# A change to a kernel

A Trainium2 kernel in raw Bass. Each change is traced through the code before it is run; then its result is given, and at the end why.

## The inputs

From the reference program:

~~~python
kernel_name = 'mk_audio_tower_d1_tok_audfeat4096_r4_b67b80'
~~~

The reference program's inputs, by name, type and shape:

~~~text
x: float32 [32, 256, 256]
L0_tok_W_proj: float32 [1024, 1024]
L0_tok_b_proj: float32 [1024]
L0_tok_ln_g: float32 [1024]
L0_tok_ln_b: float32 [1024]
L0_tok_W_wgen: float32 [1024, 40]
L0_tok_b_wgen: float32 [40]
L0_tok_W_ff: float32 [1024, 1024]
L0_tok_b_ff: float32 [1024]
L0_attn_w_qkv: float32 [1536, 1024]
L0_attn_b_qkv: float32 [1536]
L0_attn_w_o: float32 [1024, 512]
L0_attn_b_o: float32 [1024]
L0_ffn_up: float32 [16, 64, 256]
L0_ffn_down: float32 [16, 256, 64]
L0_ffn_perm: int32 [1024]
~~~

## The kernel

This version passes the check below. Parts that the changes do not touch are left out, as marked.

~~~python
import concourse.bass as bass
from concourse import mybir
from contextlib import ExitStack
BATCH, FRAMES, CHANNELS, STRIDE = 32, 256, 256, 4
SEQ = FRAMES // STRIDE
D = CHANNELS * STRIDE
TOKENS = BATCH * SEQ
P = 128
KB = D // P
N = 512
CH = TOKENS // N
TILES = N // P
TAPS, CONV_HEADS = 5, 8
LOGITS = TAPS * CONV_HEADS
PART = 512
HEAD = 64
PAIRS = PART // P
FF_HEADS, FF_IN, FF_MID = 16, 64, 256
FFB = 2 * FF_MID // P
# ... lines 20 to 22 left out
B_PROJ, LN_G, LN_B, B_FF, B_O, B_Q, B_K, B_V = 0, 8, 16, 24, 32, 40, 44, 48
VECS = 52
BAND = P * (P + 1)
UNITS = TILES * CONV_HEADS
def audio_tower(nc, x_t, w_proj, w_ff, w_gen, w_qkv_t, w_o_t, up, down, vecs, b_gen, perm, *outs):
    F32, F32R, I32, U8 = mybir.dt.float32, mybir.dt.float32r, mybir.dt.int32, mybir.dt.uint8
    ALU, ACT, AX = mybir.AluOpType, mybir.ActivationFunctionType, mybir.AxisListType
    h0_s = nc.dram_tensor("h0_s", [CH, P, KB * N], F32, kind="Internal").ap()
# ... lines 31 to 37 stand in the diff
        base = (nc.sbuf_base + 63) // 64 * 64
        def place(name, shape, dt, at):
            return nc.alloc_sbuf_tensor_at(name, shape, dt, offset=base + at)
        def sem(name):
            return ctx.enter_context(nc.semaphore(name))
        KIB = 1024
        R1, R2, CONST = 0, 64 * KIB, 128 * KIB
        STAGE = CONST + 7 * KIB
        LNT = STAGE + 8 * KIB
        E = LNT + 10 * KIB
        ident = place("ident", [P, P], F32, CONST)
        mean_w = place("mean_w", [P, P], F32, CONST + 512)
        negs = place("negs", [P, P], F32, CONST + 1024)
        vec = place("vec", [P, VECS], F32, CONST + 1536)
        bgen = place("bgen", [P, LOGITS], F32, CONST + 1792)
        valid = place("valid", [P, TAPS], F32, CONST + 1984)
        eps = place("eps", [P, 1], F32, CONST + 2016)
        rows = place("rows", [P, KB], I32, CONST + 2048)
# ... lines 56 to 69 left out
        vacc = place("vacc", [P, N], F32, LNT + 6 * KIB)
        rstd = place("rstd", [P, N], F32, LNT + 8 * KIB)
# ... lines 72 to 78 left out
        mean_t = place("mean_t", [P, N], F32, E + 52 * KIB)
# ... lines 80 to 90 left out
        ar_h = place("ar_h", [P, 2, N], F32R, E + 8 * KIB)
        ar_l = place("ar_l", [P, 2, N], F32R, E + 12 * KIB)
        band = place("band", [P, UNITS, P], F32, E + 16 * KIB)
        yr_h = place("yr_h", [P, 2, N], F32R, E + 32 * KIB)
        yr_l = place("yr_l", [P, 2, N], F32R, E + 36 * KIB)
        lg = place("lg", [LOGITS, N], F32, E + 40 * KIB)
        mt = place("mt", [P, N], F32, E + 42 * KIB)
# ... lines 98 to 112 stand in the diff
        qk_l = place("qk_l", [P, 2, N], F32R, E + 36 * KIB)
        pr = place("pr", [P, 2, N], F32, E + 40 * KIB)
# ... lines 115 to 137 stand in the diff
        masks_ok = sem("masks_ok")
        stage_ld = [sem(f"stage_ld{i}") for i in range(4)]
        w_hi = sem("w_hi")
        w_lo_v = sem("w_lo_v")
        w_lo_g = sem("w_lo_g")
        wg_ok = sem("wg_ok")
        zero_ok, band_zeroed = sem("zero_ok"), sem("band_zeroed")
        a_ld = [sem(f"a_ld{k}") for k in range(KB)]
        a_hi, a_lo, a_used, a_mm, a_ev = (sem(s) for s in ("a_hi", "a_lo", "a_used", "a_mm", "a_ev"))
        a_st = [sem(f"a_st{g}") for g in range(2)]
        ln_pool, ln_mean, ln_d, ln_sq, ln_var, ln_std, ln_rstd = (
            sem(s) for s in ("ln_pool", "ln_mean", "ln_d", "ln_sq", "ln_var", "ln_std", "ln_rstd"))
        st_copied, st_st = sem("st_copied"), sem("st_st")
        b_ld, y_cent = sem("b_ld"), sem("y_cent")
        y_scaled, y_b, yr_hi, yr_lo, yr_used, lg_ev, lgt_mm = (
            sem(s) for s in ("y_scaled", "y_b", "yr_hi", "yr_lo", "yr_used", "lg_ev", "lgt_mm"))
        sm5, exp5, skewed, band_ld = (sem(s) for s in ("sm5", "exp5", "skewed", "band_ld"))
        yt_mm, at_mm, yt_hi, ar_hi, yt_lo, ar_lo = (
            sem(s) for s in ("yt_mm", "at_mm", "yt_hi", "ar_hi", "yt_lo", "ar_lo"))
        cv_mm, cv_hi, cv_lo, ff_mm, ff_ev, ff_add = (
            sem(s) for s in ("cv_mm", "cv_hi", "cv_lo", "ff_mm", "ff_ev", "ff_add"))
        res_ld = [sem(f"res_ld{i}") for i in range(2)]
        fo_st = [sem(f"fo_st{i}") for i in range(2)]
        c_ld, xc_sc, xc_hi, xc_lo, xc_used = (sem(s) for s in ("c_ld", "xc_sc", "xc_hi", "xc_lo", "xc_used"))
        v_mm, v_hi, v_lo, qk_mm, qk_hi, qk_lo = (
            sem(s) for s in ("v_mm", "v_hi", "v_lo", "qk_mm", "qk_hi", "qk_lo"))
        s_mm, s_masked, s_max, s_sub, s_exp, s_sum, s_rec, s_norm = (
            sem(s) for s in ("s_mm", "s_masked", "s_max", "s_sub", "s_exp", "s_sum", "s_rec", "s_norm"))
        pt_mm, pt_hi, pt_lo, pv_mm, vo_ev, vo_st = (
# ... lines 167 to 174 stand in the diff
        def since(e, s, c, per, k):
            if isinstance(c, int):
                if c * per + k > 0:
                    e.wait_ge(s, c * per + k)
            else:
                e.wait_ge(s, c * per + k)
        def chunks(e, first, last, body):
            body(first)
            if last - first > 1:
                with e.Fori(first + 1, last) as c:
                    body(c)
# ... lines 186 to 190 left out
        def weight_units():
            units = []
            for half in range(2):
                for k in range(KB):
                    cols = slice(half * N, half * N + N)
                    units.append((w_proj[k * P:(k + 1) * P, cols], wp_h[:, k, cols], wp_l[:, k, cols], "v"))
            for half in range(2):
                for k in range(KB):
                    cols = slice(half * N, half * N + N)
# ... lines 200 to 217 left out
        U_PROJ, U_FF, U_V, U_Q, U_K, U_O, U_UP, U_DN, U_END = 0, 16, 32, 40, 48, 56, 64, 68, 72
        lo_before = [[sum(1 for u in units[:n] if u[3] == who) for n in range(len(units) + 1)] for who in "vg"]
        def wait_units(e, upto):
            if lo_before[0][upto]:
                e.wait_ge(w_lo_v, lo_before[0][upto])
            if lo_before[1][upto]:
                e.wait_ge(w_lo_g, lo_before[1][upto])
        def unit_load(e, u):
            if u >= 4:
                who = 0 if units[u - 4][3] == "v" else 1
                e.wait_ge((w_lo_v, w_lo_g)[who], lo_before[who][u - 3])
            src = units[u][0]
            if u >= U_DN:
                for i in range(4):
                    e.dma_start(stage[:, u % 4, i * P:(i + 1) * P].rearrange("p (b d) -> p b d", b=2),
                                src[:, i]).then_inc(stage_ld[u % 4], 16)
            else:
                dst = stage[:, u % 4, :]
                if u >= U_UP:
                    for i in range(2):
                        for s in range(2):
                            e.dma_start(stage[64 * s:64 * s + 64, u % 4, i * FF_MID:(i + 1) * FF_MID],
                                        up[4 * (u - U_UP) + 2 * i + s]).then_inc(stage_ld[u % 4], 16)
                else:
                    e.dma_start(dst, src).then_inc(stage_ld[u % 4], 16)
# ... lines 243 to 257 left out
        def unit_hi(act, u):
            act.wait_ge(stage_ld[u % 4], slot_count(u))
            for i, (st, h, _) in enumerate(unit_views(u)):
                ins = act.activation(h, st, ACT.Copy)
            ins.then_inc(w_hi, 1)
# ... lines 263 to 269 left out
        def split3(pe, o, w_hl, x_hl, start, stop):
            (wh, wl), (xh, xl) = w_hl, x_hl
            pe.matmul(o, wh, xh, start=start, stop=False)
            pe.matmul(o, wh, xl, start=False, stop=False)
            return pe.matmul(o, wl, xh, start=False, stop=stop)
        def ln_sum_pool(g, L, blk):
            g.tensor_tensor(acc[:, :], blk(0), blk(1), ALU.add).then_inc(ln_pool, 1)
            for k in range(2, KB):
                since(g, ln_pool, L, 14, k - 1)
                g.tensor_tensor(acc[:, :], acc[:, :], blk(k), ALU.add).then_inc(ln_pool, 1)
        def ln_mean_pe(pe, L):
            since(pe, ln_pool, L, 14, 7)
            since(pe, ln_std, L - 1, 1, 1)
            pe.matmul(bank[LN_BANK][:, :], mean_w[:, :], acc[:, :], start=True, stop=True).then_inc(ln_mean, 1)
# ... lines 284 to 287 left out
        def ln_square_act(act, L, k, d):
            since(act, ln_d, L, 8, k + 1)
            if k >= 2:
                since(act, ln_pool, L, 14, 7 + max(1, k - 2))
            act.activation(sq[:, k % 2, :], d, ACT.Square).then_inc(ln_sq, 1)
        def ln_var_pool(g, L):
            for k in range(1, KB):
                since(g, ln_sq, L, 8, k + 1)
                if k == 1:
                    g.tensor_tensor(vacc[:, :], sq[:, 0, :], sq[:, 1, :], ALU.add).then_inc(ln_pool, 1)
                else:
                    since(g, ln_pool, L, 14, 7 + k - 1)
                    g.tensor_tensor(vacc[:, :], vacc[:, :], sq[:, k % 2, :], ALU.add).then_inc(ln_pool, 1)
        def ln_var_pe(pe, L):
            since(pe, ln_pool, L, 14, 14)
            since(pe, ln_d, L, 8, 8)
            pe.matmul(bank[LN_BANK][:, :], mean_w[:, :], vacc[:, :], start=True, stop=True).then_inc(ln_var, 1)
        def ln_std_act(act, L, last_scale):
            since(act, ln_var, L, 1, 1)
            last_scale(act)
            act.activation(rstd[:, :], bank[LN_BANK][:, :], ACT.Sqrt, bias=eps[:, 0:1]).then_inc(ln_std, 1)
        def ln_rstd_dve(v, L):
            since(v, ln_std, L, 1, 1)
            v.reciprocal(rstd[:, :], rstd[:, :]).then_inc(ln_rstd, 1)
            since(v, ln_rstd, L, 1, 1)
        def stat_sum_pool(g, L, k, blk):
            if k > 1:
                since(g, ln_pool, L, 14, k - 1)
            g.tensor_tensor(acc[:, :], blk(0) if k == 1 else acc[:, :], blk(k), ALU.add).then_inc(ln_pool, 1)
        def stat_copy_act(act, L, S):
            since(act, st_st, S - 1, 32, 32)
            since(act, ln_d, L - 1, 8, 8)
            since(act, ln_mean, L, 1, 1)
            act.activation(mean_t[:, :], bank[LN_BANK][:, :], ACT.Copy).then_inc(st_copied, 1)
        def stat_center_dve(v, L, S, k, src):
            if k == 0:
                since(v, st_copied, S, 1, 1)
            if k >= 2:
                since(v, ln_pool, L, 14, 7 + max(1, k - 2))
            v.tensor_tensor(sq[:, k % 2, :], src, mean_t[:, :], ALU.subtract).then_inc(ln_d, 1)
        def stat_square_act(act, L, k):
            since(act, ln_d, L, 8, k + 1)
            act.activation(sq[:, k % 2, :], sq[:, k % 2, :], ACT.Square).then_inc(ln_sq, 1)
# ... lines 331 to 343 stand in the diff
        block = ctx.enter_context(nc.Block())
        @block.sync
        def _(sp):
            for k in range(KB):
                unit_load(sp, U_PROJ + k)
                sp.dma_start(xs[:, k, :], x_t[k * P:(k + 1) * P, 0:N]).then_inc(a_ld[k], 16)
                if k == 3:
                    sp.dma_start(vec[:, :], vecs).then_inc(const_ld, 16)
                    sp.dma_start(bgen[:, :], b_gen.partition_broadcast(P)).then_inc(const_ld, 16)
                    sp.dma_start(rows[:, :], perm).then_inc(const_ld, 16)
            for k in range(KB):
                unit_load(sp, U_PROJ + KB + k)
            sp.wait_ge(zero_ok, 1)
            sp.dma_start(band_s.rearrange("(p n) -> p n", p=P), zero[:, :]).then_inc(band_zeroed, 16)
            for u in range(U_FF, U_FF + 4):
                unit_load(sp, u)
            def a_load(c):
# ... lines 361 to 373 stand in the diff
                             ho[:, 4 * g:4 * g + 4, :]).then_inc(a_st[g], 16)
            def b_load(n):
                if n == 0:
                    sp.wait_ge(band_zeroed, 16)
                elif n == 1:
# ... lines 379 to 383 left out
                sp.wait_ge(st_st, 32 * (n + 1))
                dst = db0 if n == 0 else db
                sp.dma_start(dst[:, :, :], h0_s[n]).then_inc(b_ld, 16)
                sp.dma_start(mt[:, :], stat_s[n, 0].partition_broadcast(P)).then_inc(b_ld, 16)
                sp.dma_start(rt[:, :], stat_s[n, 1].partition_broadcast(P)).then_inc(b_ld, 16)
            def band_skew(n):
# ... lines 390 to 393 left out
                dst = band_s.rearrange("(u n) -> u n", u=UNITS)[:, 0:P * (P + 1)]
                dst = dst.rearrange("u (t n) -> t u n", t=P)[:, :, 0:TAPS]
# ... lines 396 to 442 left out
            def c_load(n):
# ... lines 444 to 446 left out
                    sp.wait_ge(fo_st[i], 16 * 4 * (n + 1))
                sp.dma_start(dc[:, :, :], h1_s[n]).then_inc(c_ld, 16)
            sp.wait_ge(ff_mm, CH * KB)
# ... lines 450 to 494 stand in the diff
            for t, value in ((ident, 0.0), (mean_w, 1.0 / D), (eps, EPS), (valid, 1.0), (maskf, 1.0), (negs, OTHER)):
                g.memset(t[:, :], value).then_inc(masks_ok, 1)
# ... lines 497 to 527 left out
            def b_add(c, m):
                since(g, ff_ev, c, 8, m + 1)
                since(g, res_ld[m % 2], c, 64, 16 * (m // 2 + 1))
                g.tensor_tensor(fo[:, m % 2, :], fo[:, m % 2, :], res[:, m % 2, :], ALU.add).then_inc(ff_add, 1)
# ... lines 532 to 534 left out
            def c_norm(n):
                since(g, c_ld, n, 16, 16)
                ln_sum_pool(g, n + CH, lambda k: dc[:, k, :])
                ln_var_pool(g, n + CH)
            c_norm(0)
            for u in range(U_V, U_O):
                if units[u][3] == "g":
# ... lines 542 to 581 stand in the diff
            act.dma_start(wg_raw[:, :, :], w_gen.rearrange("(k p) n -> p k n", p=P)).then_inc(wg_ok, 16)
            def a_high(c, k):
# ... lines 584 to 593 left out
            def a_evac(c, ms):
                for m in ms:
# ... lines 596 to 598 left out
                    act.activation(ho[:, m, :], bank[m][:, :], ACT.Identity,
                                   bias=vec[:, B_PROJ + m:B_PROJ + m + 1]).then_inc(a_ev, 1)
# ... lines 601 to 728 left out
            def c_qk(c, m):
                for i, b0 in ((0, B_Q), (1, B_K)):
# ... lines 731 to 733 left out
                    act.activation(qk_h[:, i, :], bank[i][:, :], ACT.Identity,
                                   bias=vec[:, b0 + m:b0 + m + 1]).then_inc(qk_hi, 1)
# ... lines 736 to 740 left out
            def c_vals(c, m):
                for j in range(2):
# ... lines 743 to 746 left out
                    act.activation(vo[rowsj, :], bank[7][rowsj, :], ACT.Identity,
                                   bias=vec[rowsj, B_V + m:B_V + m + 1]).then_inc(vo_ev, 1)
# ... lines 749 to 752 left out
            for u in range(U_V, U_O):
                unit_hi(act, u)
            def c_step(c, ahead):
                for t in range(TILES):
                    since(act, v_mm, c, 4, t + 1)
                    since(act, pv_mm, c - 1, 8, 8)
# ... lines 759 to 764 stand in the diff
                if ahead:
# ... lines 766 to 771 stand in the diff
                    c_std(c + 1)
                if ahead:
                    for k in range(KB):
# ... lines 775 to 813 stand in the diff
                    since(act, g_lo, c, 32, 4 * a + i - 3)
                    act.activation(gt[:, i, :], bank[i][:, :], ACT.Gelu).then_inc(gelu_ok, 1)
# ... lines 816 to 838 stand in the diff
        def _(v):
            def a_low(c, k):
                since(v, a_hi, c, 8, k + 1)
                v.tensor_tensor(xa_l[:, k, :], xs[:, k, :], xa_h[:, k, :].bitcast(F32),
                                ALU.subtract).then_inc(a_lo, 1)
# ... lines 844 to 849 left out
            v.tensor_tensor(wg_l[:, :, :], wg_raw[:, :, :], wg_h[:, :, :].bitcast(F32), ALU.subtract).then_inc(wg_ok, 1)
# ... lines 851 to 1006 left out
            def c_step(c, ahead):
# ... lines 1008 to 1029 left out
                c_pt(c, 2)
                c_softmax_in(c, 3)
                c_softmax_out(c, 3)
# ... lines 1033 to 1094 stand in the diff
                        v.tensor_tensor(g_l[:, i, :], gt[:, i, :], g_h[:, i, :].bitcast(F32),
# ... lines 1096 to 1110 stand in the diff
                ms = A_GROUPS[g]
                if k == 0:
                    since(pe, a_ev, c - 1, 8, ms[-1] + 1)
                    if g == 2:
                        since(pe, ln_std, c - 1, 1, 1)
# ... lines 1116 to 1119 left out
                for m in ms:
                    cols = slice(m * P, (m + 1) * P)
                    mm = split3(pe, bank[m][:, :], (wp_h[:, k, cols], wp_l[:, k, cols]),
                                (xa_h[:, k, :], xa_l[:, k, :]), k == 0, k == KB - 1)
                    if k == KB - 1:
                        mm.then_inc(a_mm, 1)
                if g == 2 and k < KB - 1:
                    mm.then_inc(a_used, 1)
# ... lines 1128 to 1308 left out
            def c_mix(c, m):
                for j in range(2):
# ... lines 1311 to 1313 left out
                    for t in range(TILES):
                        cols = slice(t * P, (t + 1) * P)
                        pair = slice(m * P, (m + 1) * P)
                        mm = split3(pe, bank[7][:, cols], (v_h[:, t, pair], v_l[:, t, pair]),
                                    (pt_h[:, j, cols], pt_l[:, j, cols]), True, True)
                    mm.then_inc(pv_mm, 1)
            def c_step(c, ahead):
                c_values(c)
                c_qk(c, 0)
                c_scores(c, 0)
                if ahead:
                    ln_mean_pe(pe, c + 1 + CH)
                c_qk(c, 1)
                c_turn(c, 0)
                c_scores(c, 1)
                c_qk(c, 2)
                c_mix(c, 0)
                c_turn(c, 1)
                c_scores(c, 2)
                if ahead:
                    ln_var_pe(pe, c + 1 + CH)
                c_qk(c, 3)
                c_mix(c, 1)
                c_turn(c, 2)
                c_scores(c, 3)
                c_mix(c, 2)
                c_turn(c, 3)
                c_mix(c, 3)
            ln_mean_pe(pe, CH)
# ... lines 1343 to 1367 stand in the diff
                    since(pe, xd_lo, c, 8, a + 1)
                since(pe, gelu_ok, c, 32, 4 * a + i - 3)
                r = slice(FF_IN * j, FF_IN * (j + 1))
                cols = slice(blk * P, (blk + 1) * P)
                mm = split3(pe, bank[i][:, :], (up_h[r, a, cols], up_l[r, a, cols]),
                            (xd_h[r, a, :], xd_l[r, a, :]), True, True)
                mm.then_inc(up_mm, 1)
            def ff_down(c, a, i):
                since(pe, g_lo, c, 32, 4 * a + i + 1)
                if i == 0:
                    since(pe, d_ev, c, 8, a - 1)
                mm = split3(pe, bank[4 + a % 2][:, :], (dn_h[:, FFB * a + i, :], dn_l[:, FFB * a + i, :]),
                            (g_h[:, i, :], g_l[:, i, :]), i == 0, i == FFB - 1)
                mm.then_inc(g_used, 1)
            def d_step(c, ahead):
                for a in range(KB):
# ... lines 1384 to 1399 stand in the diff
            chunks(pe, 0, CH - 1, lambda c: d_step(c, True))
            d_step(CH - 1, False)
A_GROUPS = [(0, 1, 2), (3, 4, 5), (6, 7)]
YT_BANK, AT_BANK, CV_BANK = 0, 2, 4
# ... lines 1404 to 1409 stand in the diff
    import numpy as np
    import concourse.bacc as bacc
    from concourse.bass_utils import run_bass_kernel_spmd
    a = {k: np.asarray(v) for k, v in inputs.items()}
    def cols(v):
# ... lines 1415 to 1434 left out
        args.append(nc.dram_tensor(name, v.shape, mybir.dt.from_np(v.dtype), kind="ExternalInput").ap())
# ... lines 1436 to 1441 left out
~~~

## The check

Each version is built for the chip and then run in the instruction-level simulator with its race detector on. The run must end, and the outputs must be finite and agree with the reference within bounds. A version can fail by a data race, a semaphore race, a deadlock, NaN or inf, wrong values, a read of memory that it has not written, or a refusal by the build. The simulator fills memory that was never written with NaN and refuses most reads of bytes that still belong to an earlier tile.

## Change 1, to the kernel above

~~~diff
--- before.py
+++ after.py
@@ -31,7 +31,7 @@
     h1_s = nc.dram_tensor("h1_s", [CH, P, KB * N], F32, kind="Internal").ap()
     vals_s = nc.dram_tensor("vals_s", [CH, P, PAIRS * N], F32, kind="Internal").ap()
     h2_s = [nc.dram_tensor(f"h2_s{c}", [D, N], F32, kind="Internal").ap() for c in range(CH)]
-    stat_s = nc.dram_tensor("stat_s", [CH, 2, N], F32, kind="Internal").ap()
+    stat_s = nc.dram_tensor("stat_s", [2 * CH, 2, N], F32, kind="Internal").ap()
     band_s = nc.dram_tensor("band_s", [UNITS * BAND], F32, kind="Internal").ap()
     ctx = ExitStack()
     with ctx:
@@ -98,15 +98,15 @@
         rt = place("rt", [P, N], F32, E + 44 * KIB)
         res = place("res", [P, 2, N], F32, E + 46 * KIB)
         fo = place("fo", [P, 2, N], F32, E + 50 * KIB)
-        wq_h = place("wq_h", [P, KB, PART], F32R, R1)
-        wq_l = place("wq_l", [P, KB, PART], F32R, R1 + 16 * KIB)
+        dc = place("dc", [P, KB, N], F32, R1)
+        v_h = place("v_h", [P, TILES, PART], F32R, R1 + 16 * KIB)
+        v_l = place("v_l", [P, TILES, PART], F32R, R1 + 24 * KIB)
         wk_h = place("wk_h", [P, KB, PART], F32R, R1 + 32 * KIB)
         wk_l = place("wk_l", [P, KB, PART], F32R, R1 + 48 * KIB)
         wv_h = place("wv_h", [P, KB, PART], F32R, R2)
         wv_l = place("wv_l", [P, KB, PART], F32R, R2 + 16 * KIB)
-        dc = place("dc", [P, KB, N], F32, R2 + 32 * KIB)
-        v_h = place("v_h", [P, TILES, PART], F32R, R2 + 48 * KIB)
-        v_l = place("v_l", [P, TILES, PART], F32R, R2 + 56 * KIB)
+        wq_h = place("wq_h", [P, KB, PART], F32R, R2 + 32 * KIB)
+        wq_l = place("wq_l", [P, KB, PART], F32R, R2 + 48 * KIB)
         xc_h = place("xc_h", [P, KB, N], F32R, E)
         xc_l = place("xc_l", [P, KB, N], F32R, E + 16 * KIB)
         qk_h = place("qk_h", [P, 2, N], F32R, E + 32 * KIB)
@@ -115,23 +115,25 @@
         pt_h = place("pt_h", [P, 2, N], F32R, E + 44 * KIB)
         pt_l = place("pt_l", [P, 2, N], F32R, E + 48 * KIB)
         vo = place("vo", [P, N], F32, E + 52 * KIB)
-        wo_h = place("wo_h", [P, PAIRS, D], F32R, R1)
-        wo_l = place("wo_l", [P, PAIRS, D], F32R, R1 + 16 * KIB)
-        vs = place("vs", [P, PAIRS, N], F32, E)
-        vs_h = place("vs_h", [P, PAIRS, N], F32R, E + 8 * KIB)
-        vs_l = place("vs_l", [P, PAIRS, N], F32R, E + 16 * KIB)
-        h2 = place("h2", [P, KB, N], F32, E + 24 * KIB)
-        up_h = place("up_h", [P, KB, FF_MID], F32R, R2)
-        up_l = place("up_l", [P, KB, FF_MID], F32R, R2 + 8 * KIB)
-        dn_h = place("dn_h", [P, KB * FFB, P], F32R, R2 + 16 * KIB)
-        dn_l = place("dn_l", [P, KB * FFB, P], F32R, R2 + 32 * KIB)
-        hg = place("hg", [P, 2 * KB, N], F32, R1)
-        dd = place("dd", [P, KB, N], F32, R1 + 32 * KIB)
-        gt = place("gt", [P, FFB, N], F32, R1 + 48 * KIB)
-        g_h = place("g_h", [P, FFB, N], F32R, R1 + 56 * KIB)
-        g_l = place("g_l", [P, FFB, N], F32R, R2 + 48 * KIB)
+        wo_h = place("wo_h", [P, PAIRS, D], F32R, R2)
+        wo_l = place("wo_l", [P, PAIRS, D], F32R, R2 + 16 * KIB)
+        vs_h = place("vs_h", [P, PAIRS, N], F32R, R1)
+        vs_l = place("vs_l", [P, PAIRS, N], F32R, R1 + 8 * KIB)
+        vs = place("vs", [P, PAIRS, N], F32, E + 16 * KIB)
+        h2 = [place(f"h2_{i}", [P, KB, N], F32, E + 32 * i * KIB) for i in range(2)]
+        up_h = place("up_h", [P, KB, FF_MID], F32R, R1 + 16 * KIB)
+        up_l = place("up_l", [P, KB, FF_MID], F32R, R1 + 24 * KIB)
+        dn_h = place("dn_h", [P, KB * FFB, P], F32R, R1 + 32 * KIB)
+        dn_l = place("dn_l", [P, KB * FFB, P], F32R, R1 + 48 * KIB)
+        gt = place("gt", [P, FFB, N], F32, R2)
+        g_h = place("g_h", [P, FFB, N], F32R, R2 + 8 * KIB)
+        g_l = place("g_l", [P, FFB, N], F32R, R1)
+        hg = place("hg", [P, 2 * KB, N], F32, R2 + 16 * KIB)
+        dd = place("dd", [P, KB, N], F32, R2 + 48 * KIB)
         xd_h = place("xd_h", [P, KB, N], F32R, E)
         xd_l = place("xd_l", [P, KB, N], F32R, E + 16 * KIB)
+        mtd = place("mtd", [P, N], F32, E + 48 * KIB)
+        rtd = place("rtd", [P, N], F32, E + 50 * KIB)
         bank = [ctx.enter_context(nc.psum_tensor(f"bank{i}", [P, N], F32)) for i in range(8)]
         LN_BANK = 6
         const_ld = sem("const_ld")
@@ -167,8 +169,9 @@
             sem(s) for s in ("pt_mm", "pt_hi", "pt_lo", "pv_mm", "vo_ev", "vo_st"))
         vs_ld, vs_hi, vs_lo, vs_used, o_mm, o_ev = (
             sem(s) for s in ("vs_ld", "vs_hi", "vs_lo", "vs_used", "o_mm", "o_ev"))
-        o_ld = [sem(f"o_ld{g}") for g in range(2)]
-        o_st = [sem(f"o_st{g}") for g in range(2)]
+        o_ld = [[sem(f"o_ld{i}{g}") for g in range(2)] for i in range(2)]
+        o_st = [[sem(f"o_st{i}{g}") for g in range(2)] for i in range(2)]
+        d_ld, d_cent = sem("d_ld"), sem("d_cent")
         g_ld, xd_sc, xd_hi, xd_lo = (sem(s) for s in ("g_ld", "xd_sc", "xd_hi", "xd_lo"))
         up_mm, gelu_ok, g_hi, g_lo, g_used, d_ev, d_st, dn_zero = (
             sem(s) for s in ("up_mm", "gelu_ok", "g_hi", "g_lo", "g_used", "d_ev", "d_st", "dn_zero"))
@@ -331,13 +334,13 @@
         def stat_mean_pe(pe, L):
             since(pe, ln_pool, L, 14, 7)
             pe.matmul(bank[LN_BANK][:, :], mean_w[:, :], acc[:, :], start=True, stop=True).then_inc(ln_mean, 1)
-        def stat_var_pe(pe, L, S):
+        def stat_var_pe(pe, L, S, b=LN_BANK):
             since(pe, ln_pool, L, 14, 14)
             since(pe, st_copied, S, 1, 1)
-            pe.matmul(bank[LN_BANK][:, :], mean_w[:, :], vacc[:, :], start=True, stop=True).then_inc(ln_var, 1)
-        def stat_std_act(act, L):
+            pe.matmul(bank[b][:, :], mean_w[:, :], vacc[:, :], start=True, stop=True).then_inc(ln_var, 1)
+        def stat_std_act(act, L, b=LN_BANK):
             since(act, ln_var, L, 1, 1)
-            act.activation(rstd[:, :], bank[LN_BANK][:, :], ACT.Sqrt, bias=eps[:, 0:1]).then_inc(ln_std, 1)
+            act.activation(rstd[:, :], bank[b][:, :], ACT.Sqrt, bias=eps[:, 0:1]).then_inc(ln_std, 1)
         def stat_recip_dve(v, L):
             since(v, ln_std, L, 1, 1)
             v.reciprocal(rstd[:, :], rstd[:, :]).then_inc(ln_rstd, 1)
@@ -361,13 +364,13 @@
                 for k in range(KB):
                     sp.wait_ge(a_lo, (c - 1) * KB + k + 1)
                     sp.dma_start(xs[:, k, :], x_t[k * P:(k + 1) * P, c * N:(c + 1) * N]).then_inc(a_ld[k], 16)
-            def stat_store(L, i):
+            def stat_store(S, i):
                 if i == 0:
-                    sp.wait_ge(st_copied, L + 1)
-                    sp.dma_start(stat_s[L, 0:1, :], mean_t[0:1, :]).then_inc(st_st, 16)
+                    sp.wait_ge(st_copied, S + 1)
+                    sp.dma_start(stat_s[S, 0:1, :], mean_t[0:1, :]).then_inc(st_st, 16)
                 else:
-                    sp.wait_ge(ln_rstd, L + 1)
-                    sp.dma_start(stat_s[L, 1:2, :], rstd[0:1, :]).then_inc(st_st, 16)
+                    sp.wait_ge(ln_rstd, S + 1 if S < CH else S + CH + 1)
+                    sp.dma_start(stat_s[S, 1:2, :], rstd[0:1, :]).then_inc(st_st, 16)
             def a_store(c, g):
                 sp.wait_ge(a_ev, c * KB + 4 * g + 4)
                 sp.dma_start(h0_s[c, :, g * 4 * N:(g + 1) * 4 * N],
@@ -450,45 +453,70 @@
             c_load(0)
             for u in range(U_V, U_O):
                 unit_load(sp, u)
+            def vs_load(c):
+                if c == 0:
+                    sp.wait_ge(qk_mm, 8 * CH)
+                else:
+                    sp.wait_ge(vs_lo, 4 * c)
+                sp.wait_ge(vo_st, 16 * 4 * (c + 1))
+                sp.dma_start(vs[:, :, :], vals_s[c]).then_inc(vs_ld, 16)
+            def h2_load(c):
+                if c == 0:
+                    sp.wait_ge(qk_mm, 8 * CH)
+                elif c == 1:
+                    sp.wait_ge(pv_mm, 8 * CH)
+                else:
+                    sp.wait_ge(ln_d, 8 * (2 * CH + c - 1))
+                for g in range(2):
+                    if c >= 2:
+                        sp.wait_ge(o_st[c % 2][g], 16 * (c // 2))
+                    sp.dma_start(h2[c % 2][:, 4 * g:4 * g + 4, :], h1_s[c, :, g * 4 * N:(g + 1) * 4 * N])\
+                      .then_inc(o_ld[c % 2][g], 16)
             def vo_store(c, m):
                 sp.wait_ge(vo_ev, 8 * c + 2 * m + 2)
                 sp.dma_start(vals_s[c, :, m * N:(m + 1) * N], vo[:, :]).then_inc(vo_st, 16)
             for c in range(CH):
                 if c + 1 < CH:
                     c_load(c + 1)
+                else:
+                    for u in range(U_O, U_O + 4):
+                        unit_load(sp, u)
                 for m in range(PAIRS):
                     vo_store(c, m)
-            def vs_load(c):
-                if c == 0:
-                    sp.wait_ge(pv_mm, 8 * CH)
-                else:
-                    sp.wait_ge(vs_lo, 4 * c)
-                sp.wait_ge(vo_st, 16 * 4 * CH)
-                sp.dma_start(vs[:, :, :], vals_s[c]).then_inc(vs_ld, 16)
-            def h2_load(c, g):
-                if c > 0:
-                    sp.wait_ge(o_st[g], 16 * c)
-                sp.dma_start(h2[:, 4 * g:4 * g + 4, :], h1_s[c, :, g * 4 * N:(g + 1) * 4 * N])\
-                  .then_inc(o_ld[g], 16)
-            vs_load(0)
-            for u in range(U_O, U_UP):
-                unit_load(sp, u)
-                if u == U_O + 3:
-                    h2_load(0, 0)
-                    h2_load(0, 1)
+                    if c + 1 == CH:
+                        unit_load(sp, U_O + 4 + m)
+                        if m == 1:
+                            vs_load(0)
+                            h2_load(0)
             for u in range(U_UP, U_END):
                 unit_load(sp, u)
+            h2_load(1)
+            def d_stat_load(n):
+                sp.wait_ge(st_st, 32 * (CH + n + 1))
+                if n > 0:
+                    sp.wait_ge(xd_sc, 8 * n)
+                sp.dma_start(mtd[:, :], stat_s[CH + n, 0].partition_broadcast(P)).then_inc(d_ld, 16)
+                sp.dma_start(rtd[:, :], stat_s[CH + n, 1].partition_broadcast(P)).then_inc(d_ld, 16)
             for c in range(CH):
                 if c + 1 < CH:
                     vs_load(c + 1)
+                if c > 0:
+                    stat_store(CH + c - 1, 0)
                 for g in range(2):
                     sp.wait_ge(o_ev, 8 * c + 4 * g + 4)
-                    sp.dma_start(h2_s[c][g * 4 * P:(g + 1) * 4 * P, :]
-                                 .rearrange("(k p) n -> p k n", p=P),
-                                 h2[:, 4 * g:4 * g + 4, :]).then_inc(o_st[g], 16)
-                if c + 1 < CH:
-                    for g in range(2):
-                        h2_load(c + 1, g)
+                    sp.dma_start(h2_s[c][g * 4 * P:(g + 1) * 4 * P, :].rearrange("(k p) n -> p k n", p=P),
+                                 h2[c % 2][:, 4 * g:4 * g + 4, :]).then_inc(o_st[c % 2][g], 16)
+                if c > 0 and c + 1 < CH:
+                    h2_load(c + 1)
+                if c > 0:
+                    stat_store(CH + c - 1, 1)
+                if c == 1:
+                    d_stat_load(0)
+            d_stat_load(1)
+            stat_store(2 * CH - 1, 0)
+            stat_store(2 * CH - 1, 1)
+            for n in range(2, CH):
+                d_stat_load(n)
             sp.wait_ge(d_st, 16 * KB * CH)
         @block.gpsimd
         def _(g):
@@ -542,40 +570,49 @@
                     unit_lo(g, u)
             with g.Fori(1, CH) as n:
                 c_norm(n)
+            g.wait_ge(v_mm, 4 * CH)
             for u in range(U_O, U_UP):
                 unit_lo(g, u)
+            g.wait_ge(pv_mm, 8 * CH)
             g.memset(dn_h[:, :, :].bitcast(F32), 0.0).then_inc(dn_zero, 1)
             g.memset(dn_l[:, :, :].bitcast(F32), 0.0).then_inc(dn_zero, 1)
             g.wait_ge(dn_zero, 2)
             for u in range(U_UP, U_END):
                 unit_lo(g, u)
+            def o_sum(c):
+                for k in range(1, KB):
+                    g.wait_ge(o_ev, 8 * c + k + 1)
+                    stat_sum_pool(g, 2 * CH + c, k, lambda i: h2[c % 2][:, i, :])
             def gather(n):
                 for half in range(2):
-                    g.wait_ge(o_st[half], 16 * (n + 1))
-                if n == 0:
+                    g.wait_ge(o_st[n % 2][half], 16 * (n // 2 + 1))
+                if n == 1:
                     g.wait_ge(o_mm, 8 * CH)
                 if n >= 2:
                     g.wait_ge(d_st, 16 * KB * (n - 1))
                 for k in range(KB):
-                    g.indirect_dma_start(out=hg[:, (n % 2) * KB + k, :], out_offset=None, in_=h2_s[n],
+                    g.indirect_dma_start(out=hg[:, hg_block(n) + k, :], out_offset=None, in_=h2_s[n],
                                          in_offset=bass.IndirectOffsetOnAxis(ap=rows[:, k:k + 1], axis=0))\
                      .then_inc(g_ld, 16)
-            def d_norm(n):
-                g.wait_ge(g_ld, 16 * KB * (n + 1))
-                ln_sum_pool(g, n + 2 * CH, lambda k: hg[:, (n % 2) * KB + k, :])
-                ln_var_pool(g, n + 2 * CH)
+            def scatter(c, k):
+                g.wait_ge(d_ev, 8 * c + k + 1)
+                g.indirect_dma_start(out=outs[c],
+                                     out_offset=bass.IndirectOffsetOnAxis(ap=rows[:, k:k + 1], axis=0),
+                                     in_=hg[:, hg_block(c) + k, :], in_offset=None).then_inc(d_st, 16)
             g.wait_ge(const_ld, 48)
-            gather(0)
-            d_norm(0)
+            o_sum(0)
+            for c in range(1, CH):
+                ln_var_pool(g, 2 * CH + c - 1)
+                if c == 1:
+                    gather(0)
+                o_sum(c)
+            gather(1)
+            ln_var_pool(g, 3 * CH - 1)
             for c in range(CH):
-                if c + 1 < CH:
+                if c > 0 and c + 1 < CH:
                     gather(c + 1)
-                    d_norm(c + 1)
                 for k in range(KB):
-                    g.wait_ge(d_ev, 8 * c + k + 1)
-                    g.indirect_dma_start(out=outs[c],
-                                         out_offset=bass.IndirectOffsetOnAxis(ap=rows[:, k:k + 1], axis=0),
-                                         in_=hg[:, (c % 2) * KB + k, :], in_offset=None).then_inc(d_st, 16)
+                    scatter(c, k)
             g.wait_ge(d_st, 16 * KB * CH)
         @block.scalar
         def _(act):
@@ -759,6 +796,9 @@
                     act.activation(v_h[:, t, :], bank[t][:, :], ACT.Copy).then_inc(v_hi, 1)
                 c_qk(c, 0)
                 c_softmax_exp(c, 0)
+                if not ahead:
+                    for u in range(U_O, U_O + 4):
+                        unit_hi(act, u)
                 c_qk(c, 1)
                 c_pt(c, 0)
                 c_softmax_exp(c, 1)
@@ -766,6 +806,8 @@
                     c_squares(c + 1)
                 c_qk(c, 2)
                 c_vals(c, 0)
+                if not ahead:
+                    unit_hi(act, U_O + 4)
                 c_pt(c, 1)
                 c_softmax_exp(c, 2)
                 if ahead:
@@ -775,39 +817,50 @@
                         xc_high(c + 1, k)
                 c_qk(c, 3)
                 c_vals(c, 1)
+                if not ahead:
+                    unit_hi(act, U_O + 5)
                 c_pt(c, 2)
                 c_softmax_exp(c, 3)
                 c_vals(c, 2)
+                if not ahead:
+                    unit_hi(act, U_O + 6)
                 c_pt(c, 3)
                 c_vals(c, 3)
-            chunks(act, 0, CH - 1, lambda c: c_step(c, True))
-            c_step(CH - 1, False)
-            def vs_high(c):
-                for k in range(PAIRS):
+                if not ahead:
+                    unit_hi(act, U_O + 7)
+            def vs_high(c, ks):
+                for k in ks:
                     since(act, vs_ld, c, 16, 16)
                     released(act, c - 1, k, PAIRS, vs_used, o_mm)
                     act.activation(vs_h[:, k, :], vs[:, k, :], ACT.Copy).then_inc(vs_hi, 1)
-            vs_high(0)
-            for u in range(U_O, U_UP):
-                unit_hi(act, u)
+            chunks(act, 0, CH - 1, lambda c: c_step(c, True))
+            c_step(CH - 1, False)
+            vs_high(0, range(PAIRS))
             act.wait_ge(dn_zero, 2)
             for u in range(U_UP, U_END):
                 unit_hi(act, u)
-            with act.Fori(1, CH) as c:
-                vs_high(c)
-            def d_squares(n):
-                for k in range(KB):
-                    ln_square_act(act, n + 2 * CH, k, dd[:, k, :])
-            def d_std(n):
-                if isinstance(n, int) and n == 0:
-                    last = lambda e: e.wait_ge(xc_sc, 8 * CH)
-                else:
-                    last = lambda e: since(e, xd_sc, n - 1, 8, 8)
-                ln_std_act(act, n + 2 * CH, last)
             def xd_high(n, k):
                 since(act, xd_sc, n, 8, k + 1)
                 since(act, up_mm, n - 1, 32, 4 * k + 4)
                 act.activation(xd_h[:, k, :], dd[:, k, :], ACT.Copy).then_inc(xd_hi, 1)
+            for c in range(CH):
+                if c > 0:
+                    L = 2 * CH + c - 1
+                    if c == 1:
+                        act.wait_ge(vo_st, 64 * CH)
+                    stat_copy_act(act, L, CH + c - 1)
+                    for k in range(KB):
+                        stat_square_act(act, L, k)
+                if c + 1 < CH:
+                    vs_high(c + 1, range(PAIRS - 1))
+                if c > 0:
+                    stat_std_act(act, L, VAR_BANK)
+                if c + 1 < CH:
+                    vs_high(c + 1, [PAIRS - 1])
+            for half in range(2):
+                act.wait_ge(o_st[0][half], 16 * (CH // 2))
+            xd_high(0, 0)
+            xd_high(0, 1)
             def gelus(c, a):
                 for i in range(FFB):
                     since(act, up_mm, c, 32, 4 * a + i + 1)
@@ -816,23 +869,21 @@
                     since(act, gelu_ok, c, 32, 4 * a + i + 1)
                     since(act, g_used, c, 32, 4 * a + i - 3)
                     act.activation(g_h[:, i, :], gt[:, i, :], ACT.Copy).then_inc(g_hi, 1)
-            d_squares(0)
-            d_std(0)
-            for k in range(KB):
-                xd_high(0, k)
             def d_step(c, ahead):
+                first = isinstance(c, int) and c == 0
                 for a in range(KB):
                     gelus(c, a)
-                    if ahead and a == 4:
-                        for k in range(4):
-                            ln_square_act(act, c + 1 + 2 * CH, k, dd[:, k, :])
-                    if ahead and a == 5:
-                        for k in range(4, KB):
-                            ln_square_act(act, c + 1 + 2 * CH, k, dd[:, k, :])
-                if ahead:
-                    d_std(c + 1)
-                    for k in range(KB):
-                        xd_high(c + 1, k)
+                    if first:
+                        if a == 0:
+                            stat_copy_act(act, 3 * CH - 1, 2 * CH - 1)
+                        stat_square_act(act, 3 * CH - 1, a)
+                        if a + 2 < KB:
+                            xd_high(0, a + 2)
+                    if ahead:
+                        for k in XD_SPLIT.get(a, ()):
+                            xd_high(c + 1, k)
+                if first:
+                    stat_std_act(act, 3 * CH - 1)
             chunks(act, 0, CH - 1, lambda c: d_step(c, True))
             d_step(CH - 1, False)
         @block.vector
@@ -1033,62 +1084,71 @@
                 c_pt(c, 3)
             chunks(v, 0, CH - 1, lambda c: c_step(c, True))
             c_step(CH - 1, False)
-            def o_low(c):
-                for k in range(PAIRS):
+            def o_low(c, ks):
+                for k in ks:
                     since(v, vs_hi, c, 4, k + 1)
                     v.tensor_tensor(vs_l[:, k, :], vs[:, k, :], vs_h[:, k, :].bitcast(F32),
                                     ALU.subtract).then_inc(vs_lo, 1)
-            def o_evac(c, grp):
-                since(v, o_ld[grp], c, 16, 16)
-                for m in range(4 * grp, 4 * grp + 4):
-                    since(v, o_mm, c, 8, m + 1)
-                    v.scalar_tensor_tensor(out=h2[:, m, :], in0=bank[m][:, :], scalar=vec[:, B_O + m:B_O + m + 1],
-                                           in1=h2[:, m, :], op0=ALU.add, op1=ALU.add).then_inc(o_ev, 1)
-            o_low(0)
-            def o_step(c):
-                o_evac(c, 0)
-                o_low(c + 1)
-                o_evac(c, 1)
-            with v.Fori(0, CH - 1) as c:
-                o_step(c)
-            o_evac(CH - 1, 0)
-            o_evac(CH - 1, 1)
-            def d_center(n, ks):
-                par = (n % 2) * KB
+            def o_evac(c, ms):
+                for m in ms:
+                    v.wait_ge(o_ld[c % 2][m // 4], 16 * (c // 2 + 1))
+                    v.wait_ge(o_mm, 8 * c + m + 1)
+                    v.scalar_tensor_tensor(out=h2[c % 2][:, m, :], in0=bank[m][:, :],
+                                           scalar=vec[:, B_O + m:B_O + m + 1], in1=h2[c % 2][:, m, :],
+                                           op0=ALU.add, op1=ALU.add).then_inc(o_ev, 1)
+            def o_center(c, ks):
+                for k in ks:
+                    stat_center_dve(v, 2 * CH + c, CH + c, k, h2[c % 2][:, k, :])
+            def d_prep(n, ks):
                 for k in ks:
                     if k == 0:
-                        since(v, xd_lo, n - 1, 8, 8)
-                        since(v, xd_hi, n - 1, 8, 8)
+                        since(v, g_ld, n, 16 * KB, 16 * KB)
+                        since(v, d_ld, n, 32, 32)
+                    since(v, xd_lo, n - 1, 8, k + 1)
+                    since(v, xd_hi, n - 1, 8, k + 1)
                     if isinstance(n, int):
-                        src = hg[:, par + k, :]
-                        dst = dd[:, k, :]
+                        dst, src, mean = dd[:, k, :], hg[:, hg_block(n) + k, :], mtd[:, :]
                     else:
-                        src = hg[:, bass.ds(par + k, 1), :]
-                        dst = dd[:, k:k + 1, :]
-                    if k == 0:
-                        since(v, ln_mean, n + 2 * CH, 1, 1)
-                    mean = bank[LN_BANK][:, :] if isinstance(n, int) else bank[LN_BANK][:, :].unsqueeze(1)
-                    v.tensor_tensor(dst, src, mean, ALU.subtract).then_inc(ln_d, 1)
-            def d_scale(n):
-                ln_rstd_dve(v, n + 2 * CH)
-                since(v, ln_sq, n + 2 * CH, 8, 8)
-                for k in range(KB):
-                    v.tensor_tensor(dd[:, k, :], dd[:, k, :], rstd[:, :], ALU.mult).then_inc(xd_sc, 1)
-                    since(v, xd_hi, n, 8, k + 1)
-                    v.tensor_tensor(xd_l[:, k, :], dd[:, k, :], xd_h[:, k, :].bitcast(F32),
-                                    ALU.subtract).then_inc(xd_lo, 1)
+                        dst, src, mean = dd[:, k:k + 1, :], hg[:, bass.ds(hg_block(n) + k, 1), :], mtd[:, :].unsqueeze(1)
+                    v.tensor_tensor(dst, src, mean, ALU.subtract).then_inc(d_cent, 1)
+                for k in ks:
+                    since(v, d_cent, n, 8, k + 1)
+                    v.tensor_tensor(dd[:, k, :], dd[:, k, :], rtd[:, :], ALU.mult).then_inc(xd_sc, 1)
+            def xd_low(n, k):
+                since(v, xd_sc, n, 8, k + 1)
+                since(v, xd_hi, n, 8, k + 1)
+                v.tensor_tensor(xd_l[:, k, :], dd[:, k, :], xd_h[:, k, :].bitcast(F32),
+                                ALU.subtract).then_inc(xd_lo, 1)
+            o_low(0, range(PAIRS))
+            for c in range(CH):
+                if c > 0:
+                    o_center(c - 1, range(4))
+                o_evac(c, A_GROUPS[0])
+                if c > 0:
+                    o_center(c - 1, range(4, KB))
+                o_evac(c, A_GROUPS[1])
+                if c + 1 < CH:
+                    o_low(c + 1, range(PAIRS - 1))
+                else:
+                    d_prep(0, range(4, KB))
+                o_evac(c, A_GROUPS[2])
+                if c + 1 < CH:
+                    o_low(c + 1, [PAIRS - 1])
+                if c > 0:
+                    stat_recip_dve(v, 2 * CH + c - 1)
+                if c == CH - 2:
+                    d_prep(0, range(4))
+            xd_low(0, 0)
+            xd_low(0, 1)
             def d_add(c, a):
                 since(v, g_used, c, 32, 4 * a + 4)
                 if isinstance(c, int):
-                    dst, src = hg[:, (c % 2) * KB + a, :], bank[4 + a % 2][:, :]
+                    dst, src = hg[:, hg_block(c) + a, :], bank[4 + a % 2][:, :]
                 else:
-                    dst, src = hg[:, bass.ds((c % 2) * KB + a, 1), :], bank[4 + a % 2][:, :].unsqueeze(1)
+                    dst, src = hg[:, bass.ds(hg_block(c) + a, 1), :], bank[4 + a % 2][:, :].unsqueeze(1)
                 v.tensor_tensor(dst, src, dst, ALU.add).then_inc(d_ev, 1)
-            d_center(0, range(KB))
-            for grp in range(2):
-                v.wait_ge(o_st[grp], 16 * CH)
-            d_scale(0)
             def d_step(c, ahead):
+                first = isinstance(c, int) and c == 0
                 for a in range(KB):
                     for i in range(FFB):
                         since(v, g_hi, c, 32, 4 * a + i + 1)
@@ -1096,15 +1156,21 @@
                                         ALU.subtract).then_inc(g_lo, 1)
                     if a >= 1:
                         d_add(c, a - 1)
-                    if ahead and a == 4:
-                        d_center(c + 1, range(4))
-                    if ahead and a == 5:
-                        d_center(c + 1, range(4, KB))
-                if ahead:
-                    d_scale(c + 1)
-                d_add(c, KB - 1)
+                    elif not first:
+                        d_add(c - 1, KB - 1)
+                    if first:
+                        o_center(CH - 1, [a])
+                        if a + 2 < KB:
+                            xd_low(0, a + 2)
+                    if ahead:
+                        d_prep(c + 1, XD_PREP.get(a, ()))
+                        for k in XD_SPLIT.get(a, ()):
+                            xd_low(c + 1, k)
+                if first:
+                    stat_recip_dve(v, 3 * CH - 1)
             chunks(v, 0, CH - 1, lambda c: d_step(c, True))
             d_step(CH - 1, False)
+            d_add(CH - 1, KB - 1)
         @block.tensor
         def _(pe):
             def a_group(c, g, k):
@@ -1343,25 +1409,37 @@
             ln_var_pe(pe, CH)
             chunks(pe, 0, CH - 1, lambda c: c_step(c, True))
             c_step(CH - 1, False)
-            def o_step(c):
-                if isinstance(c, int) and c == 0:
-                    pe.wait_ge(vo_ev, 8 * CH)
-                for grp in range(2):
-                    since(pe, o_ev, c - 1, 8, 4 * grp + 4)
+            def o_group(c, g, k):
+                ms = A_GROUPS[g]
+                if c == 0 and g < 2:
+                    wait_units(pe, U_O + PAIRS * g + k + 1)
+                if k == 0 and c > 0:
+                    pe.wait_ge(o_ev, 8 * (c - 1) + ms[-1] + 1)
+                if k == 0 and g == 1 and c > 1:
+                    pe.wait_ge(ln_std, 2 * CH + c - 1)
+                if k == 0 and g == 2 and c > 0:
+                    pe.wait_ge(st_copied, CH + c)
+                if g == 0:
+                    since(pe, vs_lo, c, 4, k + 1)
+                for m in ms:
+                    cols = slice(m * P, (m + 1) * P)
+                    mm = split3(pe, bank[m][:, :], (wo_h[:, k, cols], wo_l[:, k, cols]),
+                                (vs_h[:, k, :], vs_l[:, k, :]), k == 0, k == PAIRS - 1)
+                    if k == PAIRS - 1:
+                        mm.then_inc(o_mm, 1)
+                if g == 2 and k < PAIRS - 1:
+                    mm.then_inc(vs_used, 1)
+            pe.wait_ge(vo_ev, 8 * CH)
+            for c in range(CH):
+                for g in range(3):
                     for k in range(PAIRS):
-                        if grp == 0:
-                            since(pe, vs_lo, c, 4, k + 1)
-                        if isinstance(c, int) and c == 0:
-                            wait_units(pe, U_O + PAIRS * grp + k + 1)
-                        for m in range(4 * grp, 4 * grp + 4):
-                            cols = slice(m * P, (m + 1) * P)
-                            mm = split3(pe, bank[m][:, :], (wo_h[:, k, cols], wo_l[:, k, cols]),
-                                        (vs_h[:, k, :], vs_l[:, k, :]), k == 0, k == PAIRS - 1)
-                            if k == PAIRS - 1:
-                                mm.then_inc(o_mm, 1)
-                        if grp == 1 and k < PAIRS - 1:
-                            mm.then_inc(vs_used, 1)
-            chunks(pe, 0, CH, o_step)
+                        o_group(c, g, k)
+                        if c > 0 and (g, k) == (0, 2):
+                            pe.wait_ge(o_ev, 8 * c)
+                            stat_mean_pe(pe, 2 * CH + c - 1)
+                        if c > 0 and (g, k) == (2, 3):
+                            pe.wait_ge(o_ev, 8 * c + VAR_BANK + 1)
+                            stat_var_pe(pe, 2 * CH + c - 1, CH + c - 1, VAR_BANK)
             def ff_up(c, a, i):
                 j, blk = i // 2, i % 2
                 if i == 0:
@@ -1384,16 +1462,15 @@
                     for i in range(FFB):
                         if a + 1 < KB:
                             ff_up(c, a + 1, i)
+                        elif ahead:
+                            ff_up(c + 1, 0, i)
                         ff_down(c, a, i)
-                    if ahead and a == 3:
-                        ln_mean_pe(pe, c + 1 + 2 * CH)
-                if ahead:
-                    ln_var_pe(pe, c + 1 + 2 * CH)
-                    for i in range(FFB):
-                        ff_up(c + 1, 0, i)
+                    if isinstance(c, int) and c == 0 and a == 0:
+                        stat_mean_pe(pe, 3 * CH - 1)
+                if isinstance(c, int) and c == 0:
+                    stat_var_pe(pe, 3 * CH - 1, 2 * CH - 1)
             pe.wait_ge(o_ev, 8 * CH)
-            ln_mean_pe(pe, 2 * CH)
-            ln_var_pe(pe, 2 * CH)
+            pe.wait_ge(ln_std, 3 * CH - 1)
             wait_units(pe, U_END)
             for i in range(FFB):
                 ff_up(0, 0, i)
@@ -1404,6 +1481,11 @@
 GATES_AT = [{0: (0,), 1: (1, 2), 2: (3, 4), 3: (5, 6), 4: (7,)}, {4: (0, 1), 5: (2, 3), 6: (4, 5), 7: (6, 7)}]
 TURN_AFTER = [6, 8]
 PT_BANK = [2, 3]
+VAR_BANK = 3
+XD_PREP = {3: (0, 1), 4: (2, 3), 5: (4, 5), 6: (6, 7)}
+XD_SPLIT = {4: (0, 1), 5: (2, 3), 6: (4, 5), 7: (6, 7)}
+def hg_block(n):
+    return (n + 1) % 2 * KB
 def gate_turn_bank(n):
     return 0 if isinstance(n, int) and n == 0 else 7
 def kernel(**inputs):
~~~

### Trace

1. Hunks in order, with CH=4, KB=8, PAIRS=FFB=4.
   - `stat_s` grows to `2 * CH` rows.
   - Phase C, O and D buffers move in R1, R2 and E. `h2` becomes two buffers; `mtd` and `rtd` are new.
   - `o_ld` and `o_st` become 2x2; `d_ld` and `d_cent` are new.
   - `stat_var_pe` and `stat_std_act` take a bank.
   - sync: `stat_store(S, i)`, early `unit_load` of U_O, `vs_load`, `h2_load`, `d_stat_load`.
   - gpsimd: `o_sum`, `gather` and `scatter` on `hg_block`.
   - scalar: U_O casts inside the last `c_step`, split `vs_high`, statistics in the O loop and in `d_step(0)`.
   - vector: `o_evac` and `o_center` by groups, `d_prep`, `xd_low`, deferred `d_add`.
   - tensor: `o_group` on three bank groups, mean in bank 6, variance in bank 3, `ff_up(c + 1, 0, i)` moved.

2. Phase C layout. R1 holds dc 0–16 KiB, v 16–32, wk 32–64; R2 holds wv 0–32, wq 32–64. Does dc land on live phase B weights? `sp.wait_ge(ff_mm, CH * KB)` precedes `c_load(0)` and the later unit loads, so the last phase B matmuls have finished. Closed.

3. Early wo over wv. In the last `c_step`, scalar has passed `since(act, v_mm, c, 4, t + 1)` for t=0..3, so v_mm=16, before `unit_hi(act, U_O)`. Gpsimd has `g.wait_ge(v_mm, 4 * CH)` before `unit_lo`. Both writers of R2 0–32 are ordered.
   Can the queues jam? Sync loads U_O..U_O+3 after the stores of chunk 2, then alternates `vo_store(3, m)` with U_O+4+m. Scalar runs `c_vals(c, m)` before `unit_hi(act, U_O + 4 + m)`. `vs_load(0)` after m=1 needs qk_mm=32, and PE reaches `c_qk(c, 3)` before `c_mix(c, 1)`, whose value evacuation precedes only the m=1 store. No cycle.

4. E overlays.
   - vs (16–24) and h2[0] (0–16) cover xc. The wait `qk_mm, 8 * CH` covers the last Q/K reads.
   - h2[1] (32–48) covers qk, pr and pt_h. It waits for pv_mm=32, as do mtd and rtd (48–52 over pt_l) through sync order.
   - mean_t (52–54) covers vo, and `act.wait_ge(vo_st, 64 * CH)` is 256, all sixteen stores.
   - up and dn over v and wk follow pv_mm=32 on gpsimd and `dn_zero` on scalar.

5. O loop, c=0. PE issues groups (0,1,2), (3,4,5), (6,7). Group 1 waits unit U_O+8 by k=3, covering both column halves. Scalar's `vs_high(1, range(3))` depends on vs_used from group 2, which DVE need not evacuate first, so `o_low(1, range(3))` before `o_evac(0, (6, 7))` holds no cycle. `released` has a left-out body; vs_used is still three per chunk.

6. O loop, c=1.
   - PE after (0,2) waits o_ev=8, so bank 6 is evacuated, then writes the mean for L=8. Gpsimd has summed chunk 0 by then.
   - Scalar copies bank 6 (st_copied 5), and group 2 waits st_copied 5 before reusing bank 6.
   - After (2,3) PE waits o_ev=12, so bank 3 is free, and writes the variance. At c=2, group 1 waits ln_std = 9, exactly L=8's square root.
   - DVE evacuates group 1 before `o_low(2, ...)`, so o_ev=12 does not depend on later vs work.
   The Trainium skill's PSUM page says two engines on one bank and quadrant at once raise an error; these waits separate each pair.

7. Shared statistic buffers. Could rstd or mean_t be overwritten while being stored? `stat_copy_act` for L=9 has S=5 and waits st_st = 32*5 = 160, so both chunk 0 rows have landed before mean_t changes, and rstd changes later on the same engine. `stat_store(4, 1)` waits ln_rstd = 4+4+1 = 9, right because L=0..7 give eight. For S=7 it is 12. sq, acc and vacc follow one chain: pool adds for L+1 need its squares, issued after scalar's `stat_std_act` for L.

8. h2 reuse. `h2_load(2)` waits ln_d = 8*9 = 72, so `o_center(0)` is over, and gpsimd's sum precedes it through the mean; it also waits o_st[0][g]=16. `h2_load(3)` waits 80 and o_st[1][g]=16. DVE waits o_ld = 32 for these. Sync reaches `h2_load(2)` after chunk 1's stores, whose evacuation needs nothing from it.

9. Counters met by several DMAs. The DMA page of the Trainium skill warns that partial increments of two DMAs can fill one count.
   - g_ld: could gather(1) fill chunk 0's 128? It follows `o_sum(3)`, which needs o_ev=32, while `d_prep(0, range(4))` waits g_ld before any chunk 3 evacuation. Gather(2) follows scatter(0, 7), so d_ev=8, which DVE raises in `d_step(1)`, after `d_prep(1)`.
   - d_ld: load n+1 waits xd_sc = 8(n+1), after the earlier d_ld wait.
   - st_st: each next mean store follows a copy that waited for all earlier rows.
   - vo_st: `vs_load(0)` waits 64 with up to 14 stores issued. vo is one buffer, so its reuse guard would serialise these; that guard is in left-out lines.
   - o_st[1]: the chunk 3 store follows `h2_load(3)`, which already required 16.

10. hg. `hg_block(0)`=8, R2 32–48 over dead wq; `hg_block(1)`=0, R2 16–32 over wo_l, where gather(1) waits o_mm=32. Gather(2) waits d_st=128 and gather(3) waits 256. gt and g_h over wo_h, and g_l over vs_h, follow the first ff_up, issued after every O matmul.

11. Start of D. xd_h covers h2[0]; scalar waits o_st[0][half]=32, and its L=10 squares imply the centering of chunk 2. xd_l covers vs, last read by DVE's `o_low(3)`. PE waits ln_std=11 before bank 3 is used again.
    In `d_step(0)` at a=0, PE does ff_up(0, 1), ff_down(0, 0), then the mean for L=11. Scalar copies it after gelus(0, 0); DVE centers block 0; scalar squares it and runs `xd_high(0, 2)`; DVE's `xd_low(0, 2)` frees ff_up(0, 2). Only xd_lo=2 was needed earlier, and two blocks were primed. Gpsimd enters `ln_var_pool` for L=11 before any scatter. The variance uses bank 6 after st_copied=8.

12. Steady D, register c. `d_prep(c + 1)` at a=3..6 precedes `xd_high` at a=4..7. dd waits xd_lo and xd_hi of the previous chunk, and xd_h waits up_mm(c, 4k+4). At a=7 ff_up(c+1, 0, i) waits xd_lo 8(c+1)+1, raised at a=4. The deferred `d_add(c - 1, 7)` empties bank 5 before ff_down(c, 1), which waits d_ev 8c. Sync's `d_stat_load(2)` needs xd_sc=16, raised in `d_step(0)`; the last `d_add(3, 7)` stands after the loop. The indirect rows permute channels, so per-token statistics taken before the gather are unchanged.

13. Weighing: no printed line leaves a conflict open. The riskiest new access is PE's variance write into bank 3 between two chunks' outputs, closed by `pe.wait_ge(o_ev, 8 * c + VAR_BANK + 1)` and `pe.wait_ge(ln_std, 2 * CH + c - 1)`. Residual risk lies in left-out guards such as `c_vals` and `released`. The forecast is a pass.

Verdict before the run: it passes the check (chance of passing: 82 in 100).

### Result

The version deadlocked.

~~~text
DeadlockException: Deadlock detected!
simulate(): machine quiescent with 14 timeline(s) still parked — deadlock:
  Core 0: DVE waits for ACT, ACT waits for DVE.
  The program has branches, so an instruction said to be still to come may never run.
  Core 0: DVE is stuck at I-5536 (TensorTensor, kernel.py:1120): xd_hi (Sem208) is 9 and must be >= 10. ACT I-3325 (Activation, kernel.py:845) would add 1, but comes 1 instruction after I-3323, where ACT is stuck; 14 more instructions would add to it.
  Core 0: ACT is stuck at I-3323 (Activation, kernel.py:333): ln_d (Sem129) is 93 a
~~~

## Trying a fix

DVE needs xd_hi 10 and has 9; ACT's line starts "ln_d is 93 a" and is cut. Ten is `xd_low(1, 1)`, at a=4 of `d_step(0)`. Line 333 is `stat_square_act`; with ln_d at 93 = 88 + 5, ACT is at block 5, a=5. By a=4 ACT has issued `xd_high(0, 0..6)` and `xd_high(1, 0..1)`, nine; the tenth, `xd_high(0, 7)`, follows that square, whose centering DVE issues only at a=5. The `a + 2` schedule sets this off: it ends at a=5, while `XD_SPLIT` starts chunk 1 at a=4. In the same way `xd_low(1, 0)` lifts xd_lo to 8 in place of block 7. Chunk 0 must be split on both engines before a=4. Priming four blocks and running `a + 4` does that and leaves the steady tables alone.

~~~diff
--- before.py
+++ after.py
@@ -862,4 +862,6 @@
             xd_high(0, 0)
             xd_high(0, 1)
+            xd_high(0, 2)
+            xd_high(0, 3)
             def gelus(c, a):
                 for i in range(FFB):
@@ -878,6 +880,6 @@
                             stat_copy_act(act, 3 * CH - 1, 2 * CH - 1)
                         stat_square_act(act, 3 * CH - 1, a)
-                        if a + 2 < KB:
-                            xd_high(0, a + 2)
+                        if a + 4 < KB:
+                            xd_high(0, a + 4)
                     if ahead:
                         for k in XD_SPLIT.get(a, ()):
@@ -1141,4 +1143,6 @@
             xd_low(0, 0)
             xd_low(0, 1)
+            xd_low(0, 2)
+            xd_low(0, 3)
             def d_add(c, a):
                 since(v, g_used, c, 32, 4 * a + 4)
@@ -1161,6 +1165,6 @@
                     if first:
                         o_center(CH - 1, [a])
-                        if a + 2 < KB:
-                            xd_low(0, a + 2)
+                        if a + 4 < KB:
+                            xd_low(0, a + 4)
                     if ahead:
                         d_prep(c + 1, XD_PREP.get(a, ()))
~~~

Blocks 4 to 7 of chunk 0 are now split at a=0 to 3, so xd_hi and xd_lo both stand at 8 before chunk 1 adds to them. The two further primed blocks cover h2[0] and vs, under the same waits as the first two, and their dd blocks were scaled by `d_prep(0, range(4))`. No space is added. The remaining risk is a fault in the later chunks of phase D, which the deadlock kept from running; their printed counts agree. Chance of passing: 85 in 100.

The patched version passed the check.

The pass bears out that the fault was the order of the increments on the shared counts, which the patch still shares, and that no later wait of phase D blocks in the simulator; the patched version was not run on a chip. It cures the fault. "Chunk 0 must be split on both engines before a=4" is too strict: priming three blocks with `a + 3` would finish block 7 in trip 4, ahead of `XD_SPLIT`. The first `gelus` now stand behind two more casts.

## Why change 1 failed

The deciding rule comes from the code: `since` waits for c*8+k+1, which names a block only if all eight blocks of the earlier chunk are counted first. Before the change, the scalar engine cast all eight blocks of chunk 0 ahead of `d_step`, and those of chunk `c + 1` only after the last trip.

A chip would hang too (not run): the two engines' instruction streams hold the same unsatisfiable waits, a cause the Trainium skill's page on debugging hangs lists.

The trace in hindsight. Step 12 is where the cycle was missed. It says "`d_prep(c + 1)` at a=3..6 precedes `xd_high` at a=4..7" under the heading of register c, though `chunks` runs `body(first)` with c=0, where `first` work and `ahead` work share the trips from a=3 on. Step 11 ran only the trip at a=0.

The assumption left unchecked was that chunk 0's eight casts end before chunk 1's begin. Writing out a=4 and a=5 from `if a + 2 < KB:` beside `XD_SPLIT` would have shown it.

Step 12's "`xd_lo` 8(c+1)+1, raised at a=4" fails for c=0 as well: `xd_low(0, 6)` leaves the count at 7, so `xd_low(1, 0)` brings it only to 8, the value that stands for block 7 in `ff_up(0, 7, 0)`. Step 13's "no printed line leaves a conflict open" falls with it.

To carry over. When any trip of a loop, a peeled first one included, mixes the tail of one chunk with the head of the next on counters whose waits name a block by a running count, list the increments of every such trip in issue order, and check that the earlier chunk's full count comes before the next chunk's first increment.
